# Repacking the stacked LoRA rows to 96 partitions and moving part of the prologue's three-way weight split from the vector engine to GpSimd

A Trainium2 kernel in raw Bass, reviewed for correctness before it was run.

## The reference

~~~python
import numpy as np
import jax
import jax.numpy as jnp
def _softmax(x, axis=-1):
    return jax.nn.softmax(x, axis=axis)
def _gelu(x):
    return jax.nn.gelu(x, approximate=True)
def _silu(x):
    return jax.nn.silu(x)
def _sigmoid(x):
    return jax.nn.sigmoid(x)
def _layernorm(x, axis=-1, eps=1e-05):
    m = jnp.mean(x, axis=axis, keepdims=True)
    v = jnp.var(x, axis=axis, keepdims=True)
    return (x - m) / jnp.sqrt(v + eps)
def _scatter_add(tgt, idx, src, axis=0):
    return tgt.at[idx].add(src)
def _segment_sum(src, seg, n):
    return jax.ops.segment_sum(src, seg, n)
kernel_name = 'mk_cond_resid_d4_seqx_r4_e9dcd7'
def setup_inputs(seed: int=0):
    np.random.seed(seed)
    _w = jnp.asarray
    def _rec_inputs():
        import jax
        import jax.numpy as jnp
        _rk = jax.random.key(seed)
        x = -0.0003929 + 0.9999 * jax.random.normal(jax.random.fold_in(_rk, 1), (128, 64, 256), jnp.float32)
        _lenS = 64 - jax.random.randint(jax.random.fold_in(_rk, 7), (128,), 0, max(1, 64 // 4) + 1, jnp.int32)
        _lenS2 = 64 - jax.random.randint(jax.random.fold_in(_rk, 8), (128,), 0, max(1, 64 // 4) + 1, jnp.int32)
        itok_B_0_7 = jax.random.randint(jax.random.fold_in(_rk, 11), (128,), 0, 8, jnp.int32)
        condB_deltat = jax.random.uniform(jax.random.fold_in(_rk, 12), (128,), jnp.float32, 0.0, 1.99976)
        itok_B_0_63 = jax.random.randint(jax.random.fold_in(_rk, 13), (128,), 0, 64, jnp.int32)
        return (x, itok_B_0_7, condB_deltat, itok_B_0_63)
    x, itok_B_0_7, condB_deltat, itok_B_0_63 = _rec_inputs()
    def _L0_cond_setup():
        import jax, jax.numpy as jnp
        import numpy as np
        S, O, H = (8, 256, 256)
        B, N = (32, 128)
        key = jax.random.key(seed)
        k1, k2, k3, k4 = jax.random.split(key, 4)
        x = jax.random.normal(k1, (B, N, H), dtype=jnp.float32)
        subject_id = jax.random.randint(k2, (B,), 0, S)
        wbound = jnp.sqrt(2.0 / 6.0) * jnp.sqrt(3.0 / H)
        weight = jax.random.uniform(k3, (S, O, H), minval=-wbound, maxval=wbound, dtype=jnp.float32)
        bbound = 1.0 / jnp.sqrt(H)
        bias = jax.random.uniform(k4, (S, O), minval=-bbound, maxval=bbound, dtype=jnp.float32)
        return {'x': x, 'subject_id': subject_id, 'weight': weight, 'bias': bias}
    _L0_cond_all = _L0_cond_setup()
    _L0_cond_in = {k: v for k, v in _L0_cond_all.items() if k in ('weight', 'bias')}
    del _L0_cond_all
    def _L1_cond_setup():
        import jax, jax.numpy as jnp
        import numpy as np
        B, F, T = (64, 64, 256)
        key = jax.random.key(seed)
        k1, k2, k3, k4 = jax.random.split(key, 4)
        x = jax.random.normal(k1, (B, 2 * F, T), dtype=jnp.float32)
        delta_t = jax.random.uniform(k2, (B,), dtype=jnp.float32, minval=0.5, maxval=2.0)
        amplitudes = jax.random.uniform(k3, (F,), dtype=jnp.float32, minval=0.7, maxval=1.3)
        frequencies = jax.random.uniform(k4, (F,), dtype=jnp.float32, minval=0.0, maxval=2.0 * np.pi)
        return {'x': x, 'delta_t': delta_t, 'amplitudes': amplitudes, 'frequencies': frequencies}
    _L1_cond_all = _L1_cond_setup()
    _L1_cond_in = {k: v for k, v in _L1_cond_all.items() if k in ('amplitudes', 'frequencies')}
    del _L1_cond_all
    def _L2_cond_setup():
        import jax, jax.numpy as jnp
        import numpy as np
        NUM_CATEGORIES = 64
        INPUT_DIM = 256
        HIDDEN_DIM = 256
        B = 64
        S = 64
        key = jax.random.key(seed)
        kx, kc, kw = jax.random.split(key, 3)
        x = jax.random.normal(kx, (B, S, INPUT_DIM), dtype=jnp.float32)
        cat_ids = jax.random.randint(kc, (B,), 0, NUM_CATEGORIES, dtype=jnp.int32)
        W = 0.02 * jax.random.normal(kw, (NUM_CATEGORIES, INPUT_DIM, HIDDEN_DIM), dtype=jnp.float32)
        b = jnp.zeros((NUM_CATEGORIES, HIDDEN_DIM), dtype=jnp.float32)
        return {'x': x, 'cat_ids': cat_ids, 'W': W, 'b': b}
    _L2_cond_all = _L2_cond_setup()
    _L2_cond_in = {k: v for k, v in _L2_cond_all.items() if k in ('W', 'b')}
    del _L2_cond_all
    def _L3_cond_setup():
        import jax, jax.numpy as jnp
        import numpy as np
        B, S, D, F = (32, 128, 256, 1024)
        R_COMMON, R_DOMAIN, E = (16, 16, 8)
        ALPHA = 2.0
        def _expert_lora(x, expert_ids, Wa, Wb):
            Ab = Wa[expert_ids]
            Bb = Wb[expert_ids]
            low = jnp.einsum('bsd,brd->bsr', x, Ab)
            return ALPHA * jnp.einsum('bsr,bor->bso', low, Bb)
        key = jax.random.key(seed)
        ks = jax.random.split(key, 12)
        sd = lambda k, shape: jax.random.normal(k, shape, dtype=jnp.float32) * (1.0 / np.sqrt(shape[-1]))
        return {'hidden_states': jax.random.normal(ks[0], (B, S, D), dtype=jnp.float32), 'expert_ids': jax.random.randint(ks[1], (B,), 0, E, dtype=jnp.int32), 'wi': sd(ks[2], (F, D)), 'wo': sd(ks[3], (D, F)), 'common_wi_a': sd(ks[4], (R_COMMON, D)), 'common_wi_b': sd(ks[5], (F, R_COMMON)), 'common_wo_a': sd(ks[6], (R_COMMON, F)), 'common_wo_b': sd(ks[7], (D, R_COMMON)), 'experts_wi_a': sd(ks[8], (E, R_DOMAIN, D)), 'experts_wi_b': sd(ks[9], (F, R_DOMAIN)) * jnp.ones((E, 1, 1)) * 0.0 + sd(ks[9], (E, F, R_DOMAIN)), 'experts_wo_a': sd(ks[10], (E, R_DOMAIN, F)), 'experts_wo_b': sd(ks[11], (E, D, R_DOMAIN))}
    _L3_cond_all = _L3_cond_setup()
    _L3_cond_in = {k: v for k, v in _L3_cond_all.items() if k in ('wi', 'wo', 'common_wi_a', 'common_wi_b', 'common_wo_a', 'common_wo_b', 'experts_wi_a', 'experts_wi_b', 'experts_wo_a', 'experts_wo_b')}
    del _L3_cond_all
    return {'x': x, 'itok_B_0_7': itok_B_0_7, 'condB_deltat': condB_deltat, 'itok_B_0_63': itok_B_0_63, 'L0_cond_weight': _L0_cond_in['weight'], 'L0_cond_bias': _L0_cond_in['bias'], 'L1_cond_amplitudes': _L1_cond_in['amplitudes'], 'L1_cond_frequencies': _L1_cond_in['frequencies'], 'L2_cond_W': _L2_cond_in['W'], 'L2_cond_b': _L2_cond_in['b'], 'L3_cond_wi': _L3_cond_in['wi'], 'L3_cond_wo': _L3_cond_in['wo'], 'L3_cond_common_wi_a': _L3_cond_in['common_wi_a'], 'L3_cond_common_wi_b': _L3_cond_in['common_wi_b'], 'L3_cond_common_wo_a': _L3_cond_in['common_wo_a'], 'L3_cond_common_wo_b': _L3_cond_in['common_wo_b'], 'L3_cond_experts_wi_a': _L3_cond_in['experts_wi_a'], 'L3_cond_experts_wi_b': _L3_cond_in['experts_wi_b'], 'L3_cond_experts_wo_a': _L3_cond_in['experts_wo_a'], 'L3_cond_experts_wo_b': _L3_cond_in['experts_wo_b']}
def reference(x, itok_B_0_7, condB_deltat, itok_B_0_63, L0_cond_weight, L0_cond_bias, L1_cond_amplitudes, L1_cond_frequencies, L2_cond_W, L2_cond_b, L3_cond_wi, L3_cond_wo, L3_cond_common_wi_a, L3_cond_common_wi_b, L3_cond_common_wo_a, L3_cond_common_wo_b, L3_cond_experts_wi_a, L3_cond_experts_wi_b, L3_cond_experts_wo_a, L3_cond_experts_wo_b):
    import jax
    import jax.numpy as jnp
    def _L0_cond_ref(x, subject_id, weight, bias):
        import jax, jax.numpy as jnp
        import numpy as np
        S, O, H = (8, 256, 256)
        B, N = (32, 128)
        W = weight[subject_id]
        b = bias[subject_id]
        y = jnp.einsum('bnh,boh->bno', x, W) + b[:, None, :]
        return y
    def _L1_cond_ref(x, delta_t, amplitudes, frequencies):
        import jax, jax.numpy as jnp
        import numpy as np
        B, F, T = (64, 64, 256)
        Bn = x.shape[0]
        Fn = amplitudes.shape[0]
        a = amplitudes[None, :] ** delta_t[:, None]
        ang = frequencies[None, :] * delta_t[:, None]
        c = a * jnp.cos(ang)
        s = a * jnp.sin(ang)
        xr = x.reshape(Bn, Fn, 2, -1)
        x0, x1 = (xr[:, :, 0], xr[:, :, 1])
        out0 = c[..., None] * x0 - s[..., None] * x1
        out1 = s[..., None] * x0 + c[..., None] * x1
        return jnp.stack([out0, out1], axis=2).reshape(x.shape)
    def _L2_cond_ref(x, cat_ids, W, b):
        import jax, jax.numpy as jnp
        import numpy as np
        NUM_CATEGORIES = 64
        INPUT_DIM = 256
        HIDDEN_DIM = 256
        B = 64
        S = 64
        selected_W = W[cat_ids]
        selected_b = b[cat_ids]
        out = jnp.einsum('bsd,bdh->bsh', x, selected_W) + selected_b[:, None, :]
        return out
    def _L3_cond_ref(hidden_states, expert_ids, wi, wo, common_wi_a, common_wi_b, common_wo_a, common_wo_b, experts_wi_a, experts_wi_b, experts_wo_a, experts_wo_b):
        import jax, jax.numpy as jnp
        import numpy as np
        B, S, D, F = (32, 128, 256, 1024)
        R_COMMON, R_DOMAIN, E = (16, 16, 8)
        ALPHA = 2.0
        def _expert_lora(x, expert_ids, Wa, Wb):
            Ab = Wa[expert_ids]
            Bb = Wb[expert_ids]
            low = jnp.einsum('bsd,brd->bsr', x, Ab)
            return ALPHA * jnp.einsum('bsr,bor->bso', low, Bb)
        x = hidden_states
        hidden_i = jnp.einsum('bsd,fd->bsf', x, wi)
        hidden_i += ALPHA * jnp.einsum('bsr,fr->bsf', jnp.einsum('bsd,rd->bsr', x, common_wi_a), common_wi_b)
        hidden_i += _expert_lora(x, expert_ids, experts_wi_a, experts_wi_b)
        hidden_i = jax.nn.relu(hidden_i)
        hidden_o = jnp.einsum('bsf,df->bsd', hidden_i, wo)
        hidden_o += ALPHA * jnp.einsum('bsr,dr->bsd', jnp.einsum('bsf,rf->bsr', hidden_i, common_wo_a), common_wo_b)
        hidden_o += _expert_lora(hidden_i, expert_ids, experts_wo_a, experts_wo_b)
        return hidden_o
    x = x + _L0_cond_ref(x, itok_B_0_7, L0_cond_weight, L0_cond_bias)
    x = x + _L1_cond_ref(x, condB_deltat, L1_cond_amplitudes, L1_cond_frequencies)
    x = x + _L2_cond_ref(x, itok_B_0_63, L2_cond_W, L2_cond_b)
    x = x + _L3_cond_ref(x, itok_B_0_7, L3_cond_wi, L3_cond_wo, L3_cond_common_wi_a, L3_cond_common_wi_b, L3_cond_common_wo_a, L3_cond_common_wo_b, L3_cond_experts_wi_a, L3_cond_experts_wi_b, L3_cond_experts_wo_a, L3_cond_experts_wo_b)
    return x
_drawn_inputs = setup_inputs
def setup_inputs(seed=0):
    import zlib
    import numpy as np
    out = dict(_drawn_inputs(seed))
    spreads = {'L2_cond_b': (0.0, 0.1)}
    factors = {}
    for name, (base, spread) in spreads.items():
        noise = np.random.default_rng([zlib.crc32(name.encode()), seed]).standard_normal(out[name].shape)
        drawn = base * np.exp(spread * noise) if base else spread * noise
        out[name] = jnp.asarray(drawn.astype(out[name].dtype))
    for name, factor in factors.items():
        out[name] = (out[name] * factor).astype(out[name].dtype)
    return out
~~~

## The kernel before

This version passed the check below.

Parts that the change does not touch are left out, as marked.

~~~python
from contextlib import ExitStack
import numpy as np
import concourse.bass as bass
from concourse import mybir
FP32 = mybir.dt.float32
F32R = mybir.dt.float32r
BF16 = mybir.dt.bfloat16
I32 = mybir.dt.int32
ALU = mybir.AluOpType
ACT = mybir.ActivationFunctionType
P = 128
BATCH, SEQ, D = 128, 64, 256
F = 1024
EXPERTS, RANK = 8, 16
CATEGORIES = 64
SPG = 4
GT = SPG * SEQ
GROUPS = BATCH // SPG
TILES = GT // P
HALVES = D // P
FT = F // P
PAIRS = FT // 2
PARTS = 3
PRODUCTS = [(2, 0), (0, 2), (1, 1), (1, 0), (0, 1), (0, 0)]
STACK_ROW = {(2, 0): 0, (1, 0): 16, (0, 0): 32, (1, 1): 64, (0, 1): 80, (0, 2): 96}
STACK_MID, STACK_LOW, STACK_ROWS = 64, 96, 112
ALPHA = 2.0
REST_PLACES = 3
def spread_constants():
    spread = np.zeros((4 * RANK, STACK_ROWS), np.float32)
    for row in STACK_ROW.values():
        for r in range(RANK):
            spread[r::RANK, row + r] = 1.0
    return spread
def number_constants():
    return np.arange(P, dtype=np.float32).reshape(P, 1)
def cond_resid_kernel(nc, x, experts, delta_t, cats, w0, b0, amplitudes, frequencies, w2, b2, wi, wo,
# ... lines 38 to 42 left out
    parts_dram = nc.dram_tensor("parts_scratch", (PARTS, EXPERTS * RANK, F + D), BF16, kind="Internal").ap()
    rotation_dram = nc.dram_tensor("rotation_scratch", (2, BATCH * SEQ), FP32, kind="Internal").ap()
    ctx = ExitStack()
    with ctx:
        def sb(name, shape, dtype=FP32, stack=ctx):
            return stack.enter_context(nc.sbuf_tensor(name, shape, dtype))
        def sem(name):
            return ctx.enter_context(nc.semaphore(name))
# ... lines 51 to 56 left out
        lora_stack = sb("lora_stack", [P, EXPERTS, F + D], BF16)
        spread_sb = sb("spread_sb", [4 * RANK, STACK_ROWS], F32R)
        bias = sb("bias", [P, 2 * HALVES, BATCH])
        index_given = sb("index_given", [1, 2, BATCH], I32)
        index = sb("index", [1, 2, BATCH], I32)
        x_sb = sb("x_sb", [P, TILES, D])
        rotation = sb("rotation", [P, 2, GT])
        w2_raw = sb("w2_raw", [P, SPG, HALVES * D])
        factors_stage = sb("factors_stage", [P, SPG, FT + HALVES, 2 * RANK], F32R)
        y2_pair = sb("y2_pair", [P, HALVES, 2, GT], F32R)
        scratch = ExitStack()
        wi_nat = sb("wi_nat", [P, FT, D], FP32, scratch)
        wo_nat = sb("wo_nat", [P, HALVES, F], FP32, scratch)
        w0_nat = sb("w0_nat", [P, EXPERTS, HALVES, D], FP32, scratch)
        ia_nat = sb("ia_nat", [P, D], FP32, scratch)
        ib_nat = sb("ib_nat", [P, FT, P], FP32, scratch)
        oa_nat = sb("oa_nat", [P, F], FP32, scratch)
        ob_nat = sb("ob_nat", [P, HALVES, P], FP32, scratch)
        cia = sb("cia", [RANK, D], FP32, scratch)
        cib_nat = sb("cib_nat", [P, FT, RANK], FP32, scratch)
        coa = sb("coa", [RANK, F], FP32, scratch)
        cob_nat = sb("cob_nat", [P, HALVES, RANK], FP32, scratch)
        cia2 = sb("cia2", [RANK, D], FP32, scratch)
        coa2 = sb("coa2", [RANK, F], FP32, scratch)
        cib_t = sb("cib_t", [RANK, F], FP32, scratch)
        cob_t = sb("cob_t", [RANK, D], FP32, scratch)
        rest = sb("rest", [P, REST_PLACES, 512], FP32, scratch)
        b0_nat = sb("b0_nat", [EXPERTS, D], FP32, scratch)
        b2_nat = sb("b2_nat", [CATEGORIES, D], FP32, scratch)
        index_all = sb("index_all", [CATEGORIES, 2, BATCH], I32, scratch)
        index_f = sb("index_f", [CATEGORIES, 2, BATCH], FP32, scratch)
        one_hot = sb("one_hot", [CATEGORIES, 2, BATCH], FP32, scratch)
        rot = sb("rot", [P, 14, SEQ], FP32, scratch)
        dt_sb = sb("dt_sb", [P, 1], FP32, scratch)
        spread_in = sb("spread_in", [4 * RANK, STACK_ROWS], FP32, scratch)
        lora_parts = sb("lora_parts", [P, PARTS, F + D], BF16, scratch)
        scratch.close()
        w0_stage = sb("w0_stage", [P, SPG, PARTS, HALVES * D], BF16)
        w2_parts = sb("w2_parts", [P, SPG, PARTS, HALVES * D], BF16)
        x_parts = sb("x_parts", [P, PARTS, HALVES, GT], BF16)
        x_rest = sb("x_rest", [P, HALVES, GT])
        x_bias = sb("x_bias", [P, HALVES, GT])
# ... lines 99 to 107 left out
        low_pair = sb("low_pair", [4 * RANK, GT], F32R)
        stack_rest = sb("stack_rest", [P, GT])
        stack = sb("stack", [P, GT], BF16)
        y3 = sb("y3", [P, HALVES, GT])
        ib_stage = sb("ib_stage", [P, SPG, F], BF16)
# ... lines 113 to 115 left out
        banks = [ctx.enter_context(nc.psum_tensor(f"bank{n}", [P, 512], FP32)) for n in range(8)]
# ... lines 117 to 122 left out
        low_bank = banks[7]
        stack_bank = low_bank[0:STACK_ROWS, 0:GT]
        in_ident = sem("in_ident")
        in_index = sem("in_index")
# ... lines 127 to 135 left out
        in_numbers = sem("in_numbers")
        in_spread = sem("in_spread")
        in_w0 = [sem(f"in_w0_{i}") for i in range(EXPERTS)]
        rot_step = sem("rot_step")
        rot_sines = sem("rot_sines")
        rot_angles = sem("rot_angles")
        rot_trig = sem("rot_trig")
        rot_saved = sem("rot_saved")
        spread_ready = sem("spread_ready")
        zero_rows = sem("zero_rows")
        parts_saved = sem("parts_saved")
        in_stack = sem("in_stack")
        hot_cast = sem("hot_cast")
        hot_done = sem("hot_done")
        common_scaled = sem("common_scaled")
        pre_full = sem("pre_full")
        pre_high = sem("pre_high")
        pre_rest = sem("pre_rest")
        pre_mid = sem("pre_mid")
        pre_low = sem("pre_low")
        x_in = sem("x_in")
        rotation_in = sem("rotation_in")
        w2_in = [sem(f"w2_in{s}") for s in range(SPG)]
        out_stored = sem("out_stored")
        x_turned = sem("x_turned")
        l0_full = sem("l0_full")
        l2_full = sem("l2_full")
        low1_full = sem("low1_full")
        low2_full = sem("low2_full")
        spread1_full = sem("spread1_full")
# ... lines 166 to 203 left out
        factors_staged = sem("factors_staged")
        SPLIT2, SPLIT3, COPY = "two float32r parts", "three bfloat16 parts", "a copy"
        JOBS = []
        W0, WI, WO = ([(how, name, n) for n in range(count)] for how, name, count in
                      ((SPLIT3, "w0", EXPERTS), (SPLIT2, "wi", 4), (SPLIT2, "wo", FT // 2)))
        JOBS += [W0[0], (COPY, "cib", 0), W0[1], (COPY, "cib", 1), (COPY, "cob", 0)]
        JOBS += [WI[0], W0[2], WI[1], WI[2], W0[3], WI[3], WO[0], W0[4], (COPY, "bias", 0), WO[1], W0[5], (SPLIT2, "ia", 0)]
        JOBS += [(SPLIT2, "oa", 0), WO[2], W0[6], (SPLIT2, "oa", 1), W0[7]]
        JOBS += [(SPLIT3, "ib", 0), (SPLIT3, "ib", 1), (SPLIT3, "ob", 0), WO[3]]
        JOB_BANK = [j % 8 for j in range(len(JOBS))]
        JOB_BANK[-2:] = [1, 2]
        def job(name, n=0):
            return [i for i, (_, *which) in enumerate(JOBS) if which == [name, n]][0]
        THREES = [j for j in range(len(JOBS)) if JOBS[j][0] == SPLIT3]
        RESTS = [sum(JOBS[i][0] != COPY for i in range(j + 1)) for j in range(len(JOBS))]
        MID_LAG, LOW_LAG = 1, 2
        def job_views(j):
            how, name, n = JOBS[j]
            bank = banks[JOB_BANK[j]]
            if name == "w0":
                return bank[:, :], [w0_parts[:, n, q, :] for q in range(PARTS)]
            if name == "ia":
                return (bank[:, 0:256].rearrange("p (h e r) -> p h e r", h=HALVES, e=EXPERTS),
                        [factors[:, :, FT:FT + HALVES, RANK * q:RANK * (q + 1)].rearrange("p e h r -> p h e r")
                         for q in range(2)])
            if name == "oa":
                return (bank[:, :].rearrange("p (k e r) -> p k e r", k=4, e=EXPERTS),
                        [factors[:, :, 4 * n:4 * n + 4, RANK * q:RANK * (q + 1)].rearrange("p e k r -> p k e r")
                         for q in range(2)])
# ... lines 233 to 248 left out
        SP, SCALAR, VECTOR = mybir.EngineType.SP, mybir.EngineType.Activation, mybir.EngineType.DVE
        def job_rest(j):
            columns = D if JOBS[j][1] == "ob" else 512
            return rest[:, THREES.index(j) % REST_PLACES, 0:columns]
        def group_indices(engine, which, q):
            _, values = nc.values_load_multi_w_load_instructions(
                index[0:1, which, bass.ds(SPG * q, SPG)], engines=(engine,), min_val=0,
# ... lines 256 to 260 left out
        def _(sp):
            def load_w0(e):
                sp.dma_start(w0_nat[:, e], w0[e].rearrange("(h p) d -> p h d", p=P)).then_inc(in_w0[e], 16)
            def load_lora_b(nat, factors, t):
                sp.dma_start(nat[:, t, :].rearrange("p (e r) -> p e r", e=EXPERTS),
# ... lines 266 to 305 left out
                sp.wait_ge(x_turned, q)
                sp.dma_start(x_sb[:], x_rows[bass.ds(q, 1)].rearrange("o p t d -> p (o t) d")).then_inc(x_in, 16)
            sp.wait_ge(index_ready, 1)
            categories = group_indices(SP, 1, 0)
            for s in range(SPG):
                load_w2(0, s, categories[s])
            load_x(1)
            sp.wait_ge(pre_high, job("ob") + 1)
            sp.wait_ge(pre_mid, len(THREES))
            sp.wait_ge(pre_low, len(THREES))
            sp.dma_start(parts_dram.rearrange("q p c -> p q c"), lora_parts[:]).then_inc(parts_saved, 16)
            sp.wait_ge(rot_trig, 1)
            sp.dma_start(rotation_dram[0].rearrange("(b s) -> b s", s=SEQ), rot[:, 12, :]).then_inc(rot_saved, 16)
            sp.dma_start(rotation_dram[1].rearrange("(b s) -> b s", s=SEQ), rot[:, 13, :]).then_inc(rot_saved, 16)
            sp.wait_ge(rot_saved, 32)
            load_rotation(0)
            sp.wait_ge(parts_saved, 16)
            sp.wait_ge(zero_rows, 1)
            for (w_part, _), row in STACK_ROW.items():
                sp.dma_start(lora_stack[row:row + RANK],
                             parts_dram[w_part].rearrange("(e r) c -> r e c", r=RANK)).then_inc(in_stack, 16)
            def load_categories(q):
                categories = group_indices(SP, 1, q)
                for s in range(SPG):
                    sp.wait_ge(w2_split[s], q)
                    load_w2(q, s, categories[s])
            def load_factors(q):
# ... lines 333 to 350 left out
            sp.wait_ge(out_stored, 16 * (GROUPS + 1))
        @block.gpsimd
        def _(pool):
            steps = [0]
            def then(instruction):
                steps[0] += 1
                instruction.then_inc(rot_step, 1)
                pool.wait_ge(rot_step, steps[0])
            TWO_PI = 2.0 * np.pi
            ROUND = 1.5 * 2.0 ** 23
            C1 = 6.28125
            C2 = float(np.float32(np.round((TWO_PI - C1) * 2.0 ** 21) / 2.0 ** 21))
            C3 = float(np.float32(TWO_PI - C1 - C2))
            LIMIT = 3.1415925
            nc.gpsimd.memset(lora_stack[32:64], 0.0).then_inc(zero_rows, 1)
            pool.wait_ge(in_common, 64)
            pool.wait_ge(zero_rows, 1)
            nc.gpsimd.tensor_scalar(cia2[:], cia[:], ALPHA, 1.0, ALU.mult, ALU.mult)
            nc.gpsimd.tensor_scalar(coa2[:], coa[:], ALPHA, 1.0, ALU.mult, ALU.mult).then_inc(common_scaled, 1)
            pool.wait_ge(in_rot, 48)
            nc.gpsimd.tensor_tensor(rot[:, 2, :], rot[:, 0, :], dt_sb[:, 0:1].to_broadcast([P, SEQ]), ALU.pow)
            then(nc.gpsimd.tensor_tensor(rot[:, 3, :], rot[:, 1, :], dt_sb[:, 0:1].to_broadcast([P, SEQ]), ALU.mult))
            for at, offset, shift in ((4, 0.0, 0.0), (5, 0.25, 0.5 * np.pi)):
                angle = 8 if at == 4 else 9
                then(nc.gpsimd.tensor_scalar(rot[:, at, :], rot[:, 3, :], float(1.0 / TWO_PI), offset, ALU.mult, ALU.add))
                then(nc.gpsimd.tensor_scalar(rot[:, 6, :], rot[:, at, :], ROUND, None, ALU.add))
                then(nc.gpsimd.tensor_scalar(rot[:, 7, :], rot[:, 6, :], -ROUND, None, ALU.add))
                before = rot[:, 3, :]
                for piece, to in ((C1, at), (C2, at), (C3, at)):
                    then(nc.gpsimd.tensor_scalar(rot[:, 6, :], rot[:, 7, :], -piece, None, ALU.mult))
                    then(nc.gpsimd.tensor_tensor(rot[:, to, :], rot[:, 6, :], before, ALU.add))
                    before = rot[:, to, :]
                then(nc.gpsimd.tensor_scalar(rot[:, 6, :], rot[:, at, :], shift, LIMIT, ALU.add, ALU.min))
                last = nc.gpsimd.tensor_scalar(rot[:, angle, :], rot[:, 6, :], -LIMIT, None, ALU.max)
                if at == 4:
                    then(last)
            last.then_inc(rot_angles, 1)
            pool.wait_ge(in_spread, 16)
            nc.gpsimd.tensor_scalar(spread_sb[:], spread_in[:], ALPHA, 1.0, ALU.mult, ALU.mult).then_inc(spread_ready, 1)
            pool.wait_ge(rot_sines, 1)
            then(nc.gpsimd.tensor_tensor(rot[:, 4, :], rot[:, 2, :], rot[:, 11, :], ALU.mult))
            nc.gpsimd.tensor_scalar(rot[:, 12, :], rot[:, 4, :], 1.0, None, ALU.add)
            nc.gpsimd.tensor_tensor(rot[:, 13, :], rot[:, 2, :], rot[:, 10, :], ALU.mult).then_inc(rot_trig, 1)
            def w2_take_high(q):
                for s in range(SPG):
                    pool.wait_ge(w2_high[s], q + 1)
                    nc.gpsimd.tensor_tensor(w2_raw[:, s, :], w2_raw[:, s, :], w2_parts[:, s, 0, :],
                                            ALU.subtract).then_inc(w2_rested[s], 1)
            def w2_take_mid(q):
                for s in range(SPG):
                    pool.wait_ge(w2_mid[s], q + 1)
                    nc.gpsimd.tensor_tensor(w2_parts[:, s, 2, :], w2_raw[:, s, :], w2_parts[:, s, 1, :],
                                            ALU.subtract).then_inc(w2_split[s], 1)
            def add_bias2(q):
                pool.wait_ge(y1_done, q + 1)
                b = bias[:, HALVES:2 * HALVES, bass.ds(SPG * q, SPG)].unsqueeze(3)
                nc.gpsimd.tensor_tensor(y1_bias[:].rearrange("p h (s t) -> p h s t", s=SPG),
                                        y1[:].rearrange("p h (s t) -> p h s t", s=SPG),
                                        b.to_broadcast([P, HALVES, SPG, SEQ]), ALU.add).then_inc(y1_biased, 1)
# ... lines 410 to 420 left out
        def _(act):
# ... lines 422 to 425 left out
            for j, (how, name, n) in enumerate(JOBS):
                bank, parts = job_views(j)
                act.wait_ge(pre_full, j + 1)
                nc.scalar.copy(parts[0], bank).then_inc(pre_high, 1)
                for i in THREES:
                    if i + MID_LAG == j or (j == len(JOBS) - 1 and i + MID_LAG > j):
                        act.wait_ge(pre_rest, RESTS[i])
                        nc.scalar.copy(job_views(i)[1][1], job_rest(i)).then_inc(pre_mid, 1)
            def x_take_high(q):
                act.wait_ge(x_turned, q + 1)
                nc.scalar.copy(x_parts[:, 0], halves(turn_bank)).then_inc(x_high, 1)
            def x_take_mid(q):
                act.wait_ge(x_rested, q + 1)
                nc.scalar.copy(x_parts[:, 1], x_rest[:]).then_inc(x_mid, 1)
            def y1_take_high(q):
                act.wait_ge(y1_done, q + 1)
                nc.scalar.copy(y1_parts[:, 0], y1[:]).then_inc(y1_high, 1)
            def y1_take_mid(q):
                act.wait_ge(y1_rested, q + 1)
                nc.scalar.copy(y1_parts[:, 1], y1_rest[:]).then_inc(y1_mid, 1)
            def y2_take_high(q):
                act.wait_ge(y2_done, q + 1)
                nc.scalar.copy(y2_pair[:, :, 0], y2[:, bass.ds(q % 2, 1)].rearrange("p o h t -> p (o h) t")
                               ).then_inc(y2_high, 1)
            def low_take_high(q, summed, high):
                act.wait_ge(summed, q + 1)
                nc.scalar.copy(low_pair[0:2 * RANK], low[:]).then_inc(high, 1)
            def stack_take_high(q, full, high):
                act.wait_ge(full, q + 1)
                nc.scalar.copy(stack[0:STACK_ROWS], stack_bank).then_inc(high, 1)
            def stack_take_mid(q, rested, mid):
                act.wait_ge(rested, q + 1)
                nc.scalar.copy(stack[STACK_MID:STACK_ROWS], stack_rest[STACK_MID:STACK_ROWS]).then_inc(mid, 1)
            def hidden_take_high(g, k):
                act.wait_ge(hidden_full[k], g + 1)
                nc.scalar.activation(hid_pair[:, 2 * k:2 * k + 2, 0, :], halves(hidden_banks[k]), ACT.Relu
                                     ).then_inc(hid_high[k], 1)
            def w2_take_high(q, samples=range(SPG)):
                for s in samples:
                    act.wait_ge(w2_in[s], 16 * q + 16)
                    nc.scalar.copy(w2_parts[:, s, 0, :], w2_raw[:, s, :]).then_inc(w2_high[s], 1)
            def w2_take_mid(q, samples=range(SPG)):
                for s in samples:
                    act.wait_ge(w2_rested[s], q + 1)
                    nc.scalar.copy(w2_parts[:, s, 1, :], w2_raw[:, s, :]).then_inc(w2_mid[s], 1)
            def take_out(g):
                act.wait_ge(out_turned, g + 1)
                act.wait_ge(out_stored, 16 * g + 16)
                nc.scalar.copy(out_sb[:], turn_bank[:, :].rearrange("p (t d) -> p t d", t=TILES)
                               ).then_inc(out_taken, 1)
            def stage_ib(experts_of, samples):
                for s in samples:
                    last = nc.scalar.copy(ib_stage[0:STACK_ROWS, s, :],
                                          lora_stack[0:STACK_ROWS, bass.ds(experts_of[s], 1), 0:F].rearrange("p o c -> p (o c)"))
                last.then_inc(ib_staged, len(samples))
            def body(g, middle, front):
                n, m = g + 1, g + 2
# ... lines 483 to 490 left out
                if middle:
                    experts_of = group_indices(SCALAR, 0, n)
                    stage_ib(experts_of, [0, 1])
                    y2_take_high(n)
                if front:
# ... lines 496 to 503 left out
                if middle:
                    stage_ib(experts_of, [2, 3])
                if front:
                    y1_take_high(m)
                if middle:
                    low_take_high(n, low1_summed, low1_high)
                    stack_take_high(n, spread1_full, stack1_high)
                take_out(g)
                if middle:
                    stack_take_mid(n, stack1_rested, stack1_mid)
                if front:
                    y1_take_mid(m)
            act.wait_ge(pre_full, len(JOBS))
            act.wait_ge(pre_rest, RESTS[-1])
            act.wait_ge(pre_low, len(THREES))
            act.wait_ge(index_ready, 1)
            act.sem_inc(out_taken, 1)
            act.sem_inc(out_stored, 16)
            x_take_high(0)
            x_take_mid(0)
            act.wait_ge(rot_angles, 1)
            nc.scalar.activation(rot[:, 10, :], rot[:, 8, :], ACT.Sin)
            nc.scalar.activation(rot[:, 11, :], rot[:, 9, :], ACT.Sin).then_inc(rot_sines, 1)
            w2_take_high(0)
# ... lines 528 to 536 left out
            act.wait_ge(spread_ready, 1)
            act.wait_ge(in_stack, 16 * len(STACK_ROW))
            low_take_high(0, low1_summed, low1_high)
            w2_take_mid(1, [0, 1])
# ... lines 541 to 548 left out
            body(GROUPS - 1, False, False)
        @block.vector
        def _(dve):
            dve.wait_ge(in_index, 32)
            nc.vector.tensor_scalar(index[:, 0, :], index_given[:, 0, :], 0, EXPERTS - 1, ALU.max, ALU.min)
            nc.vector.tensor_scalar(index[:, 1, :], index_given[:, 1, :], 0, CATEGORIES - 1, ALU.max, ALU.min
                                    ).then_inc(index_ready, 1)
            def index_rows():
                dve.wait_ge(in_bias, 64)
                dve.wait_ge(in_numbers, 16)
                nc.vector.tensor_copy(index_f[:], index_all[:]).then_inc(hot_cast, 1)
                dve.wait_ge(hot_cast, 1)
                nc.vector.tensor_scalar(one_hot[:], index_f[:], numbers_sb[0:CATEGORIES, 0:1], None, ALU.is_equal
                                        ).then_inc(hot_done, 1)
            for j, (how, name, n) in enumerate(JOBS):
                if (name, n) == ("wo", 0):
                    index_rows()
                if how != COPY:
                    bank, parts = job_views(j)
                    dve.wait_ge(pre_high, j + 1)
                if how == SPLIT2:
                    nc.vector.tensor_tensor(parts[1], bank, parts[0], ALU.subtract).then_inc(pre_rest, 1)
                if how == SPLIT3:
                    order = THREES.index(j)
                    if order >= REST_PLACES:
                        dve.wait_ge(pre_low, order - REST_PLACES + 1)
                    nc.vector.tensor_tensor(job_rest(j), bank, parts[0], ALU.subtract).then_inc(pre_rest, 1)
                for i in THREES:
                    if i + LOW_LAG == j or (j == len(JOBS) - 1 and i + LOW_LAG > j):
                        dve.wait_ge(pre_mid, THREES.index(i) + 1)
                        parts = job_views(i)[1]
                        nc.vector.tensor_tensor(parts[2], job_rest(i), parts[1], ALU.subtract).then_inc(pre_low, 1)
            def stage_w0(experts_of, samples=range(SPG)):
                for s in samples:
                    last = nc.vector.tensor_copy(w0_stage[:, s].rearrange("p k c -> p (k c)"),
                                                 w0_parts[:, bass.ds(experts_of[s], 1)].rearrange("p o k c -> p (o k c)"))
                last.then_inc(w0_staged, len(samples))
            def stage_ob(experts_of):
                for s in range(SPG):
                    last = nc.vector.tensor_copy(ob_stage[0:STACK_ROWS, s, :],
                                                 lora_stack[0:STACK_ROWS, bass.ds(experts_of[s], 1), F:F + D].rearrange("p o c -> p (o c)"))
                last.then_inc(ob_staged, 1)
            def stage_ib(experts_of):
                for s in range(SPG):
                    last = nc.vector.tensor_copy(ib_stage[0:STACK_ROWS, s, :],
                                                 lora_stack[0:STACK_ROWS, bass.ds(experts_of[s], 1), 0:F].rearrange("p o c -> p (o c)"))
                last.then_inc(ib_staged, SPG)
            def stage_factors(experts_of):
                for s in range(SPG):
                    last = nc.vector.tensor_copy(factors_stage[:, s].rearrange("p k r -> p (k r)"),
                                                 factors[:, bass.ds(experts_of[s], 1)].rearrange("p o k r -> p (o k r)"))
                last.then_inc(factors_staged, 1)
            def x_take_rest(q):
                dve.wait_ge(x_high, q + 1)
                nc.vector.tensor_tensor(x_rest[:], halves(turn_bank), x_parts[:, 0], ALU.subtract).then_inc(x_rested, 1)
            def x_add_bias(q):
                b = bias[:, 0:HALVES, bass.ds(SPG * q, SPG)].unsqueeze(3)
                nc.vector.tensor_tensor(x_bias[:].rearrange("p h (s t) -> p h s t", s=SPG),
                                        turn_bank[:, :].rearrange("p (h s t) -> p h s t", h=HALVES, s=SPG),
                                        b.to_broadcast([P, HALVES, SPG, SEQ]), ALU.add).then_inc(x_biased, 1)
            def x_take_low(q):
                dve.wait_ge(x_mid, q + 1)
                nc.vector.tensor_tensor(x_parts[:, 2], x_rest[:], x_parts[:, 1], ALU.subtract).then_inc(x_split, 1)
            def hidden_take_low(g, k):
                dve.wait_ge(hid_high[k], g + 1)
# ... lines 614 to 616 left out
            def l0_sum(q):
                dve.wait_ge(l0_full, q + 1)
                dve.wait_ge(x_biased, q + 1)
                nc.vector.tensor_tensor(y0[:], halves(front_bank), x_bias[:], ALU.add).then_inc(y0_done, 1)
            def rotate(q):
                dve.wait_ge(rotation_in, 16 * q + 16)
                dve.wait_ge(y0_done, q + 1)
                nc.vector.tensor_tensor(y0_cos[:], y0[:], rotation[:, 0, :].unsqueeze(1).to_broadcast([P, HALVES, GT]),
                                        ALU.mult).then_inc(y0_cos_done, 1)
                nc.vector.tensor_tensor(y0_sin[:], y0[:], rotation[:, 1, :].unsqueeze(1).to_broadcast([P, HALVES, GT]),
                                        ALU.mult).then_inc(y0_sin_done, 1)
            def rotate_sum(q):
                dve.wait_ge(y0_cos_done, q + 1)
                dve.wait_ge(y0_sin_done, q + 1)
                nc.vector.tensor_tensor(y1[:, 0], y0_cos[:, 0], y0_sin[:, 1], ALU.subtract)
                nc.vector.tensor_tensor(y1[:, 1], y0_sin[:, 0], y0_cos[:, 1], ALU.add).then_inc(y1_done, 1)
            def y1_take_rest(q):
                dve.wait_ge(y1_high, q + 1)
                nc.vector.tensor_tensor(y1_rest[:], y1[:], y1_parts[:, 0], ALU.subtract).then_inc(y1_rested, 1)
            def y1_take_low(q):
                dve.wait_ge(y1_mid, q + 1)
                nc.vector.tensor_tensor(y1_parts[:, 2], y1_rest[:], y1_parts[:, 1], ALU.subtract).then_inc(y1_split, 1)
            def low_sum(q, full, summed):
                dve.wait_ge(full, q + 1)
                products = low_bank[0:2 * RANK, :].rearrange("p (s a t) -> p s t a", s=SPG, a=2)
                nc.vector.tensor_reduce(low[:].rearrange("p (s t) -> p s t", s=SPG), products,
                                        mybir.AxisListType.X, ALU.add).then_inc(summed, 1)
            def low_take_low(q, high, split):
                dve.wait_ge(high, q + 1)
                nc.vector.tensor_tensor(low_pair[2 * RANK:4 * RANK], low[:], low_pair[0:2 * RANK], ALU.subtract
                                        ).then_inc(split, 1)
            def stack_take_rest(q, high, rested):
                dve.wait_ge(high, q + 1)
                nc.vector.tensor_tensor(stack_rest[STACK_MID:STACK_ROWS], stack_bank[STACK_MID:STACK_ROWS],
                                        stack[STACK_MID:STACK_ROWS], ALU.subtract).then_inc(rested, 1)
            def stack_take_low(q, mid, done):
                dve.wait_ge(mid, q + 1)
                nc.vector.tensor_tensor(stack[STACK_LOW:STACK_ROWS], stack_rest[STACK_LOW:STACK_ROWS],
                                        stack[STACK_LOW:STACK_ROWS], ALU.subtract).then_inc(done, 1)
            def l2_sum(q):
                dve.wait_ge(l2_full, q + 1)
                dve.wait_ge(y1_biased, q + 1)
                nc.vector.tensor_tensor(y2[:, bass.ds(q % 2, 1)].rearrange("p o h t -> p (o h) t"),
                                        halves(front_bank), y1_bias[:], ALU.add).then_inc(y2_done, 1)
            def y2_take_low(q):
                dve.wait_ge(y2_high, q + 1)
                nc.vector.tensor_tensor(y2_pair[:, :, 1], y2[:, bass.ds(q % 2, 1)].rearrange("p o h t -> p (o h) t"),
                                        y2_pair[:, :, 0], ALU.subtract).then_inc(y2_split, 1)
            def l3_sum(g):
                dve.wait_ge(out_full, g + 1)
                nc.vector.tensor_tensor(y3[:], halves(out_bank),
                                        y2[:, bass.ds(g % 2, 1)].rearrange("p o h t -> p (o h) t"),
                                        ALU.add).then_inc(y3_done, 1)
            def body(g, middle, front):
                n, m = g + 1, g + 2
                if front:
                    next_experts_of = group_indices(VECTOR, 0, m)
                    stage_w0(next_experts_of, [0, 1])
                    x_take_rest(m)
                hidden_take_low(g, 0)
                hidden_take_low(g, 1)
# ... lines 678 to 690 left out
                if middle:
                    stage_factors(experts_of)
                low_take_low(g, low2_high, low2_split)
                stack_take_rest(g, stack2_high, stack2_rested)
# ... lines 695 to 703 left out
                    low_take_low(n, low1_high, low1_split)
                if front:
                    y1_take_rest(m)
                if middle:
                    stack_take_rest(n, stack1_high, stack1_rested)
                    stage_ob(experts_of)
                    stack_take_low(n, stack1_mid, stack1_done)
                if front:
                    y1_take_low(m)
            dve.wait_ge(pre_full, len(JOBS))
            dve.wait_ge(pre_high, len(JOBS))
            dve.wait_ge(pre_mid, len(THREES))
            dve.wait_ge(pre_rest, RESTS[-1])
            dve.wait_ge(pre_low, len(THREES))
            experts_of = group_indices(VECTOR, 0, 0)
            x_take_rest(0)
            stage_w0(experts_of)
            x_add_bias(0)
            x_take_low(0)
            stage_factors(experts_of)
            l0_sum(0)
            rotate(0)
            rotate_sum(0)
            y1_take_rest(0)
            x_take_rest(1)
            y1_take_low(0)
            x_add_bias(1)
            x_take_low(1)
            stage_w0(group_indices(VECTOR, 0, 1))
            l2_sum(0)
            y2_take_low(0)
            dve.wait_ge(rot_saved, 32)
            dve.wait_ge(parts_saved, 16)
            dve.wait_ge(spread_ready, 1)
            dve.wait_ge(in_stack, 16 * len(STACK_ROW))
            stage_ib(experts_of)
            l0_sum(1)
            low_sum(0, low1_full, low1_summed)
# ... lines 742 to 744 left out
            stack_take_rest(0, stack1_high, stack1_rested)
            stage_ob(experts_of)
            stack_take_low(0, stack1_mid, stack1_done)
            y1_take_rest(1)
# ... lines 749 to 754 left out
        def _(pe):
            pe.wait_ge(in_ident, 16)
            def free(j):
                before = [i for i in range(j) if JOB_BANK[i] == JOB_BANK[j]]
                if before:
                    pe.wait_ge(pre_high, before[-1] + 1)
                    pe.wait_ge(pre_rest, RESTS[before[-1]])
            def turn_x(q):
                pe.wait_ge(x_in, 16 * q + 16)
# ... lines 764 to 772 left out
            for j, (how, name, n) in enumerate(JOBS):
                bank = banks[JOB_BANK[j]]
                if j == len(JOBS) - 2:
                    last_there = max(i for i in range(j) if JOB_BANK[i] == 0)
                    pe.wait_ge(pre_high, last_there + 1)
                    pe.wait_ge(pre_rest, RESTS[last_there])
                    turn_x(0)
                free(j)
# ... lines 781 to 814 left out
                if name == "wi":
                    k, half = n % 2, n // 2
                    pe.wait_ge(in_wi[half], 16)
                    if n == 0:
                        pe.wait_ge(common_scaled, 1)
                        pe.wait_ge(pre_high, job("cob") + 1)
                    nc.tensor.matmul(bank[:, :], cia2[:, P * k:P * (k + 1)], cib_t[:, 512 * half:512 * half + 512],
                                     start=True, stop=True, skip_group_check=True)
# ... lines 823 to 834 left out
                last.then_inc(pre_full, 1)
            def per_sample(weights, parts, full):
                for h in range(HALVES):
                    for s in range(SPG):
# ... lines 839 to 877 left out
            def spread_low(q, split, full):
                pe.wait_ge(split, q + 1)
                nc.tensor.matmul(stack_bank, spread_sb[:], low_pair[:], start=True, stop=True).then_inc(full, 1)
            def hidden_base(k):
                for i in range(2):
# ... lines 883 to 965 left out
_INS = ['x', 'itok_B_0_7', 'condB_deltat', 'itok_B_0_63', 'L0_cond_weight', 'L0_cond_bias',
# ... lines 967 to 969 left out
_OUT = ((BATCH, SEQ, D), 'float32')
def kernel(**inputs):
# ... lines 972 to 979 left out
    for name, a in given.items():
        arrays[f"in_{name}_dram"] = a
        args.append(nc.dram_tensor(f"in_{name}_dram", a.shape, mybir.dt.from_np(a.dtype), kind="ExternalInput").ap())
    args.append(nc.dram_tensor("out_0_dram", _OUT[0], FP32, kind="ExternalOutput").ap())
# ... lines 984 to 987 left out
~~~

## The change

The stacked rank-16 products are reordered so that the six blocks fill partitions 0 to 95 without a gap. The middle and low refinements then work on prefixes starting at partition 0, and the zero fill of unused rows can go. In the prologue, GpSimd computes the third bfloat16 part for the last five weight jobs under a new semaphore, `pre_low_pool`. The vector and scalar engines drop waits they no longer need, so the first x group starts earlier. The `rest` buffer also moves to a later place in the scratch area.

~~~diff
--- before.py
+++ after.py
@@ -21,10 +21,10 @@
 FT = F // P
 PAIRS = FT // 2
 PARTS = 3
 PRODUCTS = [(2, 0), (0, 2), (1, 1), (1, 0), (0, 1), (0, 0)]
-STACK_ROW = {(2, 0): 0, (1, 0): 16, (0, 0): 32, (1, 1): 64, (0, 1): 80, (0, 2): 96}
-STACK_MID, STACK_LOW, STACK_ROWS = 64, 96, 112
+STACK_ROW = {(0, 2): 0, (1, 1): 16, (0, 1): 32, (2, 0): 48, (1, 0): 64, (0, 0): 80}
+STACK_LOWS, STACK_MIDS, STACK_ROWS = 16, 48, 96
 ALPHA = 2.0
 REST_PLACES = 3
 def spread_constants():
     spread = np.zeros((4 * RANK, STACK_ROWS), np.float32)
@@ -79,14 +79,14 @@
         cia2 = sb("cia2", [RANK, D], FP32, scratch)
         coa2 = sb("coa2", [RANK, F], FP32, scratch)
         cib_t = sb("cib_t", [RANK, F], FP32, scratch)
         cob_t = sb("cob_t", [RANK, D], FP32, scratch)
-        rest = sb("rest", [P, REST_PLACES, 512], FP32, scratch)
         b0_nat = sb("b0_nat", [EXPERTS, D], FP32, scratch)
         b2_nat = sb("b2_nat", [CATEGORIES, D], FP32, scratch)
         index_all = sb("index_all", [CATEGORIES, 2, BATCH], I32, scratch)
         index_f = sb("index_f", [CATEGORIES, 2, BATCH], FP32, scratch)
         one_hot = sb("one_hot", [CATEGORIES, 2, BATCH], FP32, scratch)
+        rest = sb("rest", [P, REST_PLACES, 512], FP32, scratch)
         rot = sb("rot", [P, 14, SEQ], FP32, scratch)
         dt_sb = sb("dt_sb", [P, 1], FP32, scratch)
         spread_in = sb("spread_in", [4 * RANK, STACK_ROWS], FP32, scratch)
         lora_parts = sb("lora_parts", [P, PARTS, F + D], BF16, scratch)
@@ -141,9 +141,8 @@
         rot_angles = sem("rot_angles")
         rot_trig = sem("rot_trig")
         rot_saved = sem("rot_saved")
         spread_ready = sem("spread_ready")
-        zero_rows = sem("zero_rows")
         parts_saved = sem("parts_saved")
         in_stack = sem("in_stack")
         hot_cast = sem("hot_cast")
         hot_done = sem("hot_done")
@@ -152,8 +151,9 @@
         pre_high = sem("pre_high")
         pre_rest = sem("pre_rest")
         pre_mid = sem("pre_mid")
         pre_low = sem("pre_low")
+        pre_low_pool = sem("pre_low_pool")
         x_in = sem("x_in")
         rotation_in = sem("rotation_in")
         w2_in = [sem(f"w2_in{s}") for s in range(SPG)]
         out_stored = sem("out_stored")
@@ -214,8 +214,9 @@
         JOB_BANK[-2:] = [1, 2]
         def job(name, n=0):
             return [i for i, (_, *which) in enumerate(JOBS) if which == [name, n]][0]
         THREES = [j for j in range(len(JOBS)) if JOBS[j][0] == SPLIT3]
+        POOL_LOWS, VECTOR_LOWS = THREES[-5:], THREES[:-5]
         RESTS = [sum(JOBS[i][0] != COPY for i in range(j + 1)) for j in range(len(JOBS))]
         MID_LAG, LOW_LAG = 1, 2
         def job_views(j):
             how, name, n = JOBS[j]
@@ -311,17 +312,16 @@
                 load_w2(0, s, categories[s])
             load_x(1)
             sp.wait_ge(pre_high, job("ob") + 1)
             sp.wait_ge(pre_mid, len(THREES))
-            sp.wait_ge(pre_low, len(THREES))
+            sp.wait_ge(pre_low_pool, len(POOL_LOWS))
             sp.dma_start(parts_dram.rearrange("q p c -> p q c"), lora_parts[:]).then_inc(parts_saved, 16)
             sp.wait_ge(rot_trig, 1)
             sp.dma_start(rotation_dram[0].rearrange("(b s) -> b s", s=SEQ), rot[:, 12, :]).then_inc(rot_saved, 16)
             sp.dma_start(rotation_dram[1].rearrange("(b s) -> b s", s=SEQ), rot[:, 13, :]).then_inc(rot_saved, 16)
             sp.wait_ge(rot_saved, 32)
             load_rotation(0)
             sp.wait_ge(parts_saved, 16)
-            sp.wait_ge(zero_rows, 1)
             for (w_part, _), row in STACK_ROW.items():
                 sp.dma_start(lora_stack[row:row + RANK],
                              parts_dram[w_part].rearrange("(e r) c -> r e c", r=RANK)).then_inc(in_stack, 16)
             def load_categories(q):
@@ -361,11 +361,9 @@
             C1 = 6.28125
             C2 = float(np.float32(np.round((TWO_PI - C1) * 2.0 ** 21) / 2.0 ** 21))
             C3 = float(np.float32(TWO_PI - C1 - C2))
             LIMIT = 3.1415925
-            nc.gpsimd.memset(lora_stack[32:64], 0.0).then_inc(zero_rows, 1)
             pool.wait_ge(in_common, 64)
-            pool.wait_ge(zero_rows, 1)
             nc.gpsimd.tensor_scalar(cia2[:], cia[:], ALPHA, 1.0, ALU.mult, ALU.mult)
             nc.gpsimd.tensor_scalar(coa2[:], coa[:], ALPHA, 1.0, ALU.mult, ALU.mult).then_inc(common_scaled, 1)
             pool.wait_ge(in_rot, 48)
             nc.gpsimd.tensor_tensor(rot[:, 2, :], rot[:, 0, :], dt_sb[:, 0:1].to_broadcast([P, SEQ]), ALU.pow)
@@ -386,8 +384,12 @@
                     then(last)
             last.then_inc(rot_angles, 1)
             pool.wait_ge(in_spread, 16)
             nc.gpsimd.tensor_scalar(spread_sb[:], spread_in[:], ALPHA, 1.0, ALU.mult, ALU.mult).then_inc(spread_ready, 1)
+            for i in POOL_LOWS:
+                pool.wait_ge(pre_mid, THREES.index(i) + 1)
+                parts = job_views(i)[1]
+                nc.gpsimd.tensor_tensor(parts[2], job_rest(i), parts[1], ALU.subtract).then_inc(pre_low_pool, 1)
             pool.wait_ge(rot_sines, 1)
             then(nc.gpsimd.tensor_tensor(rot[:, 4, :], rot[:, 2, :], rot[:, 11, :], ALU.mult))
             nc.gpsimd.tensor_scalar(rot[:, 12, :], rot[:, 4, :], 1.0, None, ALU.add)
             nc.gpsimd.tensor_tensor(rot[:, 13, :], rot[:, 2, :], rot[:, 10, :], ALU.mult).then_inc(rot_trig, 1)
@@ -454,9 +456,9 @@
                 act.wait_ge(full, q + 1)
                 nc.scalar.copy(stack[0:STACK_ROWS], stack_bank).then_inc(high, 1)
             def stack_take_mid(q, rested, mid):
                 act.wait_ge(rested, q + 1)
-                nc.scalar.copy(stack[STACK_MID:STACK_ROWS], stack_rest[STACK_MID:STACK_ROWS]).then_inc(mid, 1)
+                nc.scalar.copy(stack[0:STACK_MIDS], stack_rest[0:STACK_MIDS]).then_inc(mid, 1)
             def hidden_take_high(g, k):
                 act.wait_ge(hidden_full[k], g + 1)
                 nc.scalar.activation(hid_pair[:, 2 * k:2 * k + 2, 0, :], halves(hidden_banks[k]), ACT.Relu
                                      ).then_inc(hid_high[k], 1)
@@ -513,10 +515,8 @@
                     stack_take_mid(n, stack1_rested, stack1_mid)
                 if front:
                     y1_take_mid(m)
             act.wait_ge(pre_full, len(JOBS))
-            act.wait_ge(pre_rest, RESTS[-1])
-            act.wait_ge(pre_low, len(THREES))
             act.wait_ge(index_ready, 1)
             act.sem_inc(out_taken, 1)
             act.sem_inc(out_stored, 16)
             x_take_high(0)
@@ -570,12 +570,15 @@
                     nc.vector.tensor_tensor(parts[1], bank, parts[0], ALU.subtract).then_inc(pre_rest, 1)
                 if how == SPLIT3:
                     order = THREES.index(j)
                     if order >= REST_PLACES:
-                        dve.wait_ge(pre_low, order - REST_PLACES + 1)
+                        before = order - REST_PLACES
+                        dve.wait_ge(pre_low, min(before + 1, len(VECTOR_LOWS)))
+                        if THREES[before] in POOL_LOWS:
+                            dve.wait_ge(pre_low_pool, POOL_LOWS.index(THREES[before]) + 1)
                     nc.vector.tensor_tensor(job_rest(j), bank, parts[0], ALU.subtract).then_inc(pre_rest, 1)
-                for i in THREES:
-                    if i + LOW_LAG == j or (j == len(JOBS) - 1 and i + LOW_LAG > j):
+                for i in VECTOR_LOWS:
+                    if i + LOW_LAG == j:
                         dve.wait_ge(pre_mid, THREES.index(i) + 1)
                         parts = job_views(i)[1]
                         nc.vector.tensor_tensor(parts[2], job_rest(i), parts[1], ALU.subtract).then_inc(pre_low, 1)
             def stage_w0(experts_of, samples=range(SPG)):
@@ -646,14 +649,14 @@
                 nc.vector.tensor_tensor(low_pair[2 * RANK:4 * RANK], low[:], low_pair[0:2 * RANK], ALU.subtract
                                         ).then_inc(split, 1)
             def stack_take_rest(q, high, rested):
                 dve.wait_ge(high, q + 1)
-                nc.vector.tensor_tensor(stack_rest[STACK_MID:STACK_ROWS], stack_bank[STACK_MID:STACK_ROWS],
-                                        stack[STACK_MID:STACK_ROWS], ALU.subtract).then_inc(rested, 1)
+                nc.vector.tensor_tensor(stack_rest[0:STACK_MIDS], stack_bank[0:STACK_MIDS],
+                                        stack[0:STACK_MIDS], ALU.subtract).then_inc(rested, 1)
             def stack_take_low(q, mid, done):
                 dve.wait_ge(mid, q + 1)
-                nc.vector.tensor_tensor(stack[STACK_LOW:STACK_ROWS], stack_rest[STACK_LOW:STACK_ROWS],
-                                        stack[STACK_LOW:STACK_ROWS], ALU.subtract).then_inc(done, 1)
+                nc.vector.tensor_tensor(stack[0:STACK_LOWS], stack_rest[0:STACK_LOWS],
+                                        stack[0:STACK_LOWS], ALU.subtract).then_inc(done, 1)
             def l2_sum(q):
                 dve.wait_ge(l2_full, q + 1)
                 dve.wait_ge(y1_biased, q + 1)
                 nc.vector.tensor_tensor(y2[:, bass.ds(q % 2, 1)].rearrange("p o h t -> p (o h) t"),
@@ -709,18 +712,19 @@
                     stage_ob(experts_of)
                     stack_take_low(n, stack1_mid, stack1_done)
                 if front:
                     y1_take_low(m)
+            experts_of = group_indices(VECTOR, 0, 0)
             dve.wait_ge(pre_full, len(JOBS))
+            x_take_rest(0)
             dve.wait_ge(pre_high, len(JOBS))
+            dve.wait_ge(pre_rest, RESTS[-1])
             dve.wait_ge(pre_mid, len(THREES))
-            dve.wait_ge(pre_rest, RESTS[-1])
-            dve.wait_ge(pre_low, len(THREES))
-            experts_of = group_indices(VECTOR, 0, 0)
-            x_take_rest(0)
+            dve.wait_ge(pre_low, len(VECTOR_LOWS))
+            dve.wait_ge(pre_low_pool, POOL_LOWS.index(job("w0", EXPERTS - 1)) + 1)
             stage_w0(experts_of)
+            x_take_low(0)
             x_add_bias(0)
-            x_take_low(0)
             stage_factors(experts_of)
             l0_sum(0)
             rotate(0)
             rotate_sum(0)
~~~

## The check

The check is the build for the chip, then a run in the instruction-level simulator with its race detector on. The run must end, and the outputs must be finite and agree with the reference within bounds. The ways it can end:

A. it passes
B. a data race: two accesses to the same memory (SBUF, PSUM or DRAM) that nothing orders, a PSUM bank conflict among them
C. a semaphore race: a wait that different increments can meet, or an increment or clear that is not ordered with a wait and can change what the wait sees
D. deadlock or hang: instructions wait on each other for ever, whether the build finds the cycle, the simulator stops, or the run times out
E. NaN or inf turns up in an output or on the way
F. wrong values: finite, but they differ from the reference by more than the check allows
G. a read of memory that was never written or still holds another tile's data, or an access out of bounds
H. the build refuses the kernel: no space, an operand or instruction that the hardware rules do not allow, or a check of the builder such as low-precision accumulation
I. the chip stops the program with an error

## The review, before the run

**Stack layout.** Keys are (weight part, activation part).
- Rows 0–15 need the low part, rows 16–47 the middle part and rows 48–95 the high part.
- `stack_take_high` fills 0:96. `stack_take_mid` overwrites 0:48, and `stack_take_low` turns 0:16 into rest minus mid. This matches `STACK_ROW`.
- Six DMAs of 16 rows cover `lora_stack[0:96]` exactly, so dropping the memset leaves no unwritten row in the shown `lora_stack[0:STACK_ROWS]` reads.
- `spread_constants` follows the same table, its highest column is 95, and the matmul writes all 96 PSUM rows that are read.
- All changed operands start at partition 0.

**Split jobs.** `THREES` = [0, 2, 6, 9, 12, 15, 19, 21, 22, 23, 24]. The vector engine keeps the first six and GpSimd takes 19, 21, 22, 23, 24.
- The last vector low (job 15) is issued at j = 17, so dropping the tail clause loses nothing.
- Orders 3 to 8 wait `pre_low` ≥ 1 to 6, all issued earlier in the same queue.
- Order 9 (job 23) reuses slot 0 of order 6 and waits `pre_low_pool` ≥ 1. Order 10 (job 24) reuses slot 1 of order 7 and waits ≥ 2. Both are right.
- GpSimd waits `pre_mid`. The scalar engine raises it after waiting `pre_rest`, so both inputs are ordered. Low completion also implies the middle copy has read `rest`.
- Each of the two semaphores has one incrementing engine.
- An fp32 minus bf16 to bf16 subtract already runs on GpSimd in `w2_take_mid`.

**Deadlock.** GpSimd first passes `in_common`, `in_rot`, its own steps and `in_spread`, none of which needs the late jobs. It then needs `pre_mid` 7 to 11, produced inside the scalar loop. PE jobs 24 and 25 need only the bank readers of jobs 17 and 18. `rot_sines` comes after the GpSimd lows. The scalar engine reaches it after `x_take_mid(0)`, which needs `x_take_rest(0)`, now placed early. No cycle.

**Readers of the third parts.** `stage_w0` waits for six vector lows and two GpSimd lows (`POOL_LOWS.index(21) + 1` = 2), so `w0_parts` is complete. SP waits for all five before storing `lora_parts`.

**Scratch aliasing.** Offsets in bytes from the scratch base:
- `w0_nat` is 16384–32768. It is overlaid by the end of `w2_parts`, `x_parts` (24576), `x_rest` (27648), `x_bias` (29696) and the start of `y0`. Only PE reads it, and both engines wait `pre_full` at `len(JOBS)`.
- `w0_stage` overlays `wi_nat` and part of `wo_nat`, also finished by `pre_full`.
- `rest` is now 64128–70272. GpSimd may still read it for jobs 22–24 while group 0 starts. The early y tensors, sized from their use, end near 52 KiB. `ib_stage`, `ob_stage` and `hid_pair` land on `rest`, but their first writes come after `in_stack` or `parts_saved`, which follow all five GpSimd lows.
- `b0_nat` through `one_hot` move down to 59008–64128 and are dead by `pre_full`.

**Dropped scalar waits.** Nothing the scalar engine then writes early overlaps `rest` or the split outputs. PSUM banks of the last jobs are reused after `w0_staged`, which still follows the `pre_rest` wait.

**Index load.** `group_indices(VECTOR, 0, 0)` now precedes `pre_full`. The vector engine has already waited on its own later `hot_cast` and `pre_low` increments, so the `index` write is complete.

**Least trusted place.** `x_take_low(0)` now precedes `x_add_bias(0)`, so `x_split` no longer implies that `turn_bank` has been read. `turn_x(1)` must wait on `x_biased`, and its body is not fully shown. A PE wait on `x_split` alone would race there. The dedicated `x_biased` semaphore makes a proper wait likely. `l0_sum` waits on it itself. A hidden wait for the old `pre_low` total of 11 would hang, but nothing shown suggests one.

**Numerics.** The same products are summed in fp32 PSUM, with only the row order changed.

Chances: A 86%, B 6%, C 1%, D 3%, E 0.5%, F 1%, G 1%, H 1.3%, I 0.2%.

Forecast: A

## The result

The version passed the check.

## Why

The check passed. No run with a part left out is shown, so the slips below are reasoned from the code and are not run.

**Counts after the split.** `THREES` is [0, 2, 6, 9, 12, 15, 19, 21, 22, 23, 24]. `THREES[-5:]` leaves six lows to the vector engine and five to GpSimd.
- `pre_low` therefore ends at 6 and `pre_low_pool` at 5.
- The old waits for `len(THREES)` = 11 on `pre_low` in the scalar, SP and vector streams had to go, and each is removed or replaced.
- For job 23, `before` is 6. `min(before + 1, len(VECTOR_LOWS))` gives 6, and `dve.wait_ge(pre_low_pool, ...)` asks for 1.
- Without the `min`, the vector engine would wait there for a seventh increment that never comes.
- Without the pool wait, job 23 could overwrite `rest` slot 0 while GpSimd still reads job 19's remainder.

**The place of the GpSimd loop.** It stands before `pool.wait_ge(rot_sines, 1)`. The lows need `pre_mid`, which the scalar engine raises inside its job loop. The sines come after that loop.
- Had the loop followed that wait, GpSimd would stop at `rot_sines` and the vector engine at job 23's `pre_low_pool` wait.
- The scalar engine would stop in its loop at the `pre_rest` wait for job 23's middle copy, ahead of the `Sin` activations. That is a cycle.

**Readers of the third parts.** `stage_w0` can select any expert, so all eight third parts must be in `w0_parts`.
- Jobs 19 and 21 are experts 6 and 7, now done on GpSimd. `POOL_LOWS.index(job("w0", EXPERTS - 1)) + 1` is 2 and covers both.
- The vector queue already has this order: for job 24, `before` is 7, so the reuse wait there asks `pre_low_pool` for 2 as well. The wait before `stage_w0` states it again; `pre_low` by itself says nothing of these two parts.
- SP needs the LoRA parts as well, and `sp.wait_ge(pre_low_pool, len(POOL_LOWS))` covers all five.

**`rest` behind the scratch.** The vector engine starts group 0 while GpSimd may still read `rest` for jobs 22 to 24.
- By the shown sizes, and taking no padding, `rest` lies at 64128–70272 bytes from the scratch base.
- The tensors written early in group 0 end below it, by sizes inferred from their use.
- The vector engine's first `stage_ib` waits for `parts_saved` and `in_stack`. SP starts both only after all five pool lows.

**The stack.** The keys are (weight part, activation part).
- Rows 0–15 take the low activation part, rows 16–47 the middle and rows 48–95 the high.
- The prefixes 48 and 16 fit the copies in `stack_take_mid` and `stack_take_low`.
- The six 16-row DMAs fill `lora_stack[0:96]`, so the old zero fill has no row left to cover. A gap in `STACK_ROW` would have left unwritten rows, which the simulator holds as NaN.

**Earlier start.** `x_take_rest(0)` writes `x_rest` over `w0_nat`. It stands after `dve.wait_ge(pre_full, len(JOBS))`, by which point PE has read the weights.

**Not settled.** `x_take_low(0)` now precedes `x_add_bias(0)`. PE's full wait before it refills `turn_bank` is not among the printed lines. The pass shows that the race detector reported nothing there, but not which line provides the order.

## On a chip

A simulator pass gives no chip timing. The Trainium skill's SBUF page says that GpSimd instructions reading SBUF and vector instructions with two SBUF inputs hold a shared port exclusively, so whether the moved subtracts save time is not run. Nothing shown reports a run of this version on a chip.

## The review in hindsight

The forecast was right. The deciding step was listing `THREES` and working each wait out with numbers. That showed "Orders 3 to 8 wait `pre_low` ≥ 1 to 6", pool waits of 1 and 2 for orders 9 and 10, and a value of 2 before `stage_w0`. The scratch offsets then closed the overlap between GpSimd's late reads of `rest` and the start of group 0.

One step was incomplete. "PE jobs 24 and 25 need only the bank readers of jobs 17 and 18" leaves out `turn_x(0)`, which PE runs just before job 24. That also waits for the readers of job 16, through `RESTS[last_there]`, and for `x_in`. The readers of job 16 do not depend on the GpSimd lows. The load behind `x_in` for group 0 is not printed, but the run ended, so the conclusion stands.

The distrust of the swapped `x_take_low(0)` and `x_add_bias(0)` was well placed, since the wait that would close it is not printed.

## What to carry to other kernels

When part of a loop's work moves to another engine under a new semaphore, recompute the final value of the old one and check every wait on it, including waits for buffer reuse. Then place the new loop against the receiving engine's other waits and follow each of them back to its producer. When a wait is dropped so that work starts earlier, list what the other engines may still be reading or writing and compare its address range with the early writes.
